# A change to a kernel

A Trainium2 kernel in raw Bass. Each change is traced through the code before it is run; then its result is given, and at the end why.

## The inputs

From the reference program:

~~~python
kernel_name = 'mk_flamingo_gated_d4_seqx_r8_2fc57e'
~~~

The reference program's inputs, by name, type and shape:

~~~text
x: float32 [4, 512, 128]
ctx_1024: float32 [4, 154, 128]
fside_Bx16xSxS2_0: float32 [4, 16, 512, 154]
mask_1x1xSxS2_ik0: int32 [1, 1, 512, 154]
g_xattn: float32 [4]
g_ffn: float32 [4]
L0_xattn_Wq: float32 [128, 128]
L0_xattn_Wk: float32 [128, 128]
L0_xattn_Wv: float32 [128, 128]
L0_xattn_Wo: float32 [128, 128]
L0_xattn_W1: float32 [512, 128]
L0_xattn_b1: float32 [512]
L0_xattn_W2: float32 [128, 512]
L0_xattn_b2: float32 [128]
L0_xattn_g1: float32 [128]
L0_xattn_be1: float32 [128]
L0_xattn_g2: float32 [128]
L0_xattn_be2: float32 [128]
L0_ffn_Wr: float32 [128, 8]
L0_ffn_W1: float32 [8, 128, 512]
L0_ffn_W3: float32 [8, 128, 512]
L0_ffn_W2: float32 [8, 512, 128]
L1_xattn_W_Q: float32 [128, 1024]
L1_xattn_W_K: float32 [128, 1024]
L1_xattn_W_V: float32 [128, 1024]
L1_xattn_W_O: float32 [1024, 128]
L1_ffn_router_w: float32 [16, 128]
L1_ffn_router_bias: float32 [16]
L1_ffn_up_proj: float32 [16, 128, 64]
L1_ffn_gate_proj: float32 [16, 128, 64]
L1_ffn_down_proj: float32 [16, 64, 128]
L1_ffn_sh_gate: float32 [128, 128]
L1_ffn_sh_up: float32 [128, 128]
L1_ffn_sh_down: float32 [128, 128]
L2_xattn_Wq: float32 [128, 128]
L2_xattn_bq: float32 [128]
L2_xattn_Wk: float32 [128, 128]
L2_xattn_bk: float32 [128]
L2_xattn_Wv: float32 [128, 128]
L2_xattn_bv: float32 [128]
L2_xattn_Wo: float32 [128, 128]
L2_xattn_bo: float32 [128]
L2_ffn_Wr: float32 [8, 128]
L2_ffn_W1: float32 [8, 128, 512]
L2_ffn_W2: float32 [8, 512, 128]
L3_xattn_Wk: float32 [128, 128]
L3_xattn_Wv: float32 [128, 128]
L3_xattn_bv: float32 [128]
L3_xattn_Wq: float32 [128, 128]
L3_xattn_bq: float32 [128]
L3_xattn_Wo: float32 [128, 128]
L3_xattn_bo: float32 [128]
L3_ffn_ln1_w: float32 [128]
L3_ffn_ln1_b: float32 [128]
L3_ffn_q_w: float32 [128, 128]
L3_ffn_q_b: float32 [128]
L3_ffn_k_w: float32 [128, 128]
L3_ffn_k_b: float32 [128]
L3_ffn_v_w: float32 [128, 128]
L3_ffn_v_b: float32 [128]
L3_ffn_o_w: float32 [128, 128]
L3_ffn_o_b: float32 [128]
L3_ffn_ln2_w: float32 [128]
L3_ffn_ln2_b: float32 [128]
L3_ffn_router_w: float32 [128, 16]
L3_ffn_fc1_w: float32 [16, 128, 512]
L3_ffn_fc1_b: float32 [16, 512]
L3_ffn_fc2_w: float32 [16, 512, 128]
L3_ffn_fc2_b: float32 [16, 128]
~~~

## The kernel

This version passes the check below. Parts that the changes do not touch are left out, as marked.

~~~python
from contextlib import ExitStack, contextmanager
import numpy as np
import concourse.bass as bass
from concourse import mybir
ALU = mybir.AluOpType
ACT = mybir.ActivationFunctionType
F32 = mybir.dt.float32
I32 = mybir.dt.int32
AX_X = mybir.AxisListType.X
P = 128
B, S, D = 4, 512, 128
NT = B * S // P
TB = S // P
S2 = 154
KM_, KR = 128, S2 - 128
H = 16
HG = 4
# ... lines 18 to 30 left out
    parts = {
        "ident": (p == f) * 1.0,
        "ones": np.ones((P, P)),
        "earlier": (p < f) * 1.0,
        "first": (p == 0) * np.ones((1, P)),
        "head8": (p // 8 == np.arange(16)[None]) * (1 / np.sqrt(8.0)),
# ... lines 37 to 48 left out
    at, cols = 0, []
# ... lines 50 to 55 left out
ROWS = ["L0_xattn_g2", "L0_xattn_be2", "L0_xattn_b2", "L2_xattn_bv", "L2_xattn_bo", "L3_xattn_bv", "L3_xattn_bo",
        "L3_ffn_v_b", "L3_ffn_o_b"]
COLS = ["L0_xattn_g1", "L0_xattn_be1", "L2_xattn_bq", "L2_xattn_bk", "L3_xattn_bq", "L3_ffn_q_b", "L3_ffn_k_b",
        "L3_ffn_ln1_w", "L3_ffn_ln1_b", "L3_ffn_ln2_w", "L3_ffn_ln2_b"]
class Tally:
    def __init__(self, per, i=0):
        self.per, self.i, self.k = per, i, 0
# ... lines 63 to 66 left out
    def end(self):
        assert self.k == self.per, (self.k, self.per)
class Own:
    def __init__(self, eng, sem, base=0):
        self.eng, self.sem, self.base, self.i, self.per, self.k = eng, sem, base, 0, 0, 0
# ... lines 72 to 76 left out
    def loop(self, i, per):
        self.base, self.k, self.i, self.per = self.base + self.k, 0, i, per
    def end(self, count):
        assert self.k == self.per, (self.k, self.per)
        self.base, self.i, self.k, self.per = self.base + count * self.per, 0, 0, 0
class Model:
    def __init__(self):
        self.last_sems, self.now_sems = [], []
# ... lines 85 to 87 left out
    def sem(s):
        m.now_sems.append(nc.alloc_semaphore(f"{name}_{s}"))
        return m.now_sems[-1]
# ... lines 91 to 97 left out
def ln_stats_vector(nc, dve, own, stats, tmp, src, var_ready, std_ready, std_count=1):
# ... lines 99 to 116 left out
def attention(nc, m, c):
    nm, dv, tiles, mode = c["name"], c["dv"], c["tiles"], c["mode"]
    W = dv + 1
    n = len(tiles)
    KB = H * dv // P
    OB = 1 if dv == 8 else HG
    OH = H // OB
    NM = 1 + -(-KB // GH) + 2 * (-(-KB // 4)) + n * -(-KB // 4)
    NTT = NG + n * (HG + 1)
    with ExitStack() as ctx:
        sb = lambda s, shape: ctx.enter_context(nc.sbuf_tensor(f"{nm}_{s}", shape, F32))
        ps = lambda s, shape: ctx.enter_context(nc.psum_tensor(f"{nm}_{s}", shape, F32))
        sem = ctx.enter_context(stage(nc, m, nm))
        stats, ln = sb("stats", [P, NT, 6]), sb("ln", [P, 9, NT])
        xn, xnT = sb("xn", [P, TB, D]), sb("xnT", [P, TB * P])
        KT, KM = sb("KT", [P, KB, S2]), sb("KM", [P, H, S2])
        G = sb("G", [P, H, S2])
        NZ = TB if mode == "bias" else 2
        Z = sb("Z", [P, NZ, H, S2])
        Zr = sb("Zr", [P, 2, HG, RR])
        mask = sb("mask", [P, TB, S2]) if mode == "mask" else None
        mx = sb("mx", [P, 2, H])
        E, Er = sb("E", [P, 2, H, P]), sb("Er", [RR, 2, HG, P])
        V, Vr = sb("V", [P, H, W]), sb("Vr", [RR, HG, HG * W])
        On, rin, OT = sb("On", [P, H, dv]), sb("rin", [P, H, 1]), sb("OT", [P, KB, P])
# ... lines 142 to 147 left out
        psS, psT, psO = ps("psS", [P, 2, 512]), ps("psT", [P, 2, 512]), ps("psO", [P, 2, 512])
        psM, psY = ps("psM", [P, 512]), ps("psY", [P, 512])
# ... lines 150 to 154 left out
        s_full, s_free, t_full, t_free = sem("s_full"), sem("s_free"), sem("t_full"), sem("t_free")
        o_full, o_free, m_full, m_free = sem("o_full"), sem("o_free"), sem("m_full"), sem("m_free")
        y_full, y_free = sem("y_full"), sem("y_free")
        ctr_ready, z_ready = sem("ctr_ready"), sem("z_ready")
        block = ctx.enter_context(nc.Block())
        NY = n + (mode == "causal")
# ... lines 161 to 163 left out
        def _(sp):
            clear_last(m, sp)
            if mode == "mask":
                sp.dma_start(maski[:], m.mask.rearrange("(i p) k -> p i k", p=P)).then_inc(loaded, 16)
            if mode == "bias":
                for i in range(TB):
                    sp.dma_start(Z[:, i], m.bias[0, :, i * P:(i + 1) * P].rearrange("h p k -> p h k")).then_inc(bias_in[i], 16)
                with sp.Fori(0, B - 1) as b:
                    for i in range(TB):
                        sp.wait_ge(t_full, b * NTT + (NG + (i + 1) * (HG + 1)))
                        sp.dma_start(Z[:, i], m.bias[bass.ds(b + 1, 1), :, i * P:(i + 1) * P].rearrange(
                            "o h p k -> p (o h) k")).then_inc(bias_in[i], 16)
# ... lines 176 to 465 left out
def norm_transpose(nc, m, name, src, dst, w=None, b=None, router=None, turn=True):
    with ExitStack() as ctx:
        sb = lambda s, shape: ctx.enter_context(nc.sbuf_tensor(f"{name}_{s}", shape, F32))
        ps = lambda s, shape: ctx.enter_context(nc.psum_tensor(f"{name}_{s}", shape, F32))
        sem = ctx.enter_context(stage(nc, m, name))
        stats, ln = sb("stats", [P, NT, 6]), sb("ln", [P, 9, NT])
        psT = ps("psT", [P, NT // TB, 512])
        own_v, var_ready, std_ready = sem("own_v"), sem("var_ready"), sem("std_ready")
        x_ready, t_full, xt_ready = sem("x_ready"), sem("t_full"), sem("xt_ready")
        if router:
            r = Router(nc, sb, ps, sem, m, router)
        block = ctx.enter_context(nc.Block())
        @block.sync
        def _(sp):
            clear_last(m, sp)
        @block.scalar
        def _(act):
            act.wait_ge(var_ready, 1)
            nc.scalar.activation(ln[:, 8], ln[:, 7], ACT.Sqrt).then_inc(std_ready, 1)
            for c in range(NT // TB if turn else 0):
                act.wait_ge(t_full, c + 1)
                dst_t = m.XT[:, c * 512:(c + 1) * 512]
                if w is None:
                    nc.scalar.copy(dst_t, psT[:, c]).then_inc(xt_ready, 1)
                else:
                    nc.scalar.activation(dst_t, psT[:, c], ACT.Identity, bias=b, scale=w).then_inc(xt_ready, 1)
            if router:
                r.scalar(act)
        @block.tensor
        def _(pe):
            for t in range(NT if turn else 0):
                pe.wait_ge(x_ready, t + 1)
                last = pe.transpose(psT[:, t // TB, (t % TB) * P:(t % TB + 1) * P], dst[:, t], m.ident)
                if t % TB == TB - 1:
                    last.then_inc(t_full, 1)
            if router:
                r.tensor(pe, xt_ready)
        @block.vector
        def _(dve):
            own = Own(dve, own_v)
            ln_stats_vector(nc, dve, own, stats, ln, src, var_ready, std_ready)
            with dve.Fori(0, NT) as t:
                nc.vector.tensor_scalar(dst[:, bass.ds(t, 1), :], src[:, bass.ds(t, 1), :], ln[:, 0, bass.ds(t, 1)],
                                        ln[:, 1, bass.ds(t, 1)], ALU.subtract, ALU.mult).then_inc(x_ready, 1)
            if router:
                r.vector(dve, own)
class Router:
    def __init__(self, nc, sb, ps, sem, m, c):
        self.nc, self.m, self.c = nc, m, c
        E = c["E"]
        self.psL = ps("psL", [P, NT, E])
        self.psC = ps("psC", [P, 2, 512])
        self.L, self.eq, self.rank = sb("logits", [P, NT, E]), sb("eq", [P, NT, E]), sb("rank", [P, NT, E])
        self.hot = sb("hot", [P, 2, NT, E])
        self.v = sb("rv", [P, 12, NT])
        self.pos, self.run = sb("pos", [P, 2, NT, E]), sb("run", [P, 2, NT, E])
        self.l_ready, self.diff_ready, self.exp_ready = sem("l_ready"), sem("diff_ready"), sem("exp_ready")
        self.hot_ready, self.c_ready = sem("hot_ready"), sem("c_ready")
# ... lines 524 to 541 left out
        last = nc.scalar.activation(v[:, 3], v[:, 2], ACT.Exp)
# ... lines 543 to 547 left out
        E, kind, L, eq, rank, hot = c["E"], c["kind"], self.L, self.eq, self.rank, self.hot
        wide = lambda a: a.unsqueeze(2).broadcast_to([P, NT, E])
        order = m.const["rank%d" % E].unsqueeze(1).broadcast_to([P, NT, E])
        def step(ins):
            own.done(ins)
            own.wait()
# ... lines 554 to 625 left out
        nc, E = self.nc, self.c["E"]
# ... lines 627 to 643 left out
def experts(nc, m, name, c):
    EB, split, J = c["w1"].shape[0], c.get("split", 1), c["w1"].shape[2] // P
    C = NT // TB
    U = min(2, EB)
# ... lines 648 to 650 left out
        sb = lambda s, shape: ctx.enter_context(nc.sbuf_tensor(f"{name}_{s}", shape, F32))
        ps = lambda s, shape: ctx.enter_context(nc.psum_tensor(f"{name}_{s}", shape, F32))
        sem = ctx.enter_context(stage(nc, m, name))
# ... lines 654 to 662 left out
        y_full, y_free, part = sem("y_full"), sem("y_free"), sem("part")
        block = ctx.enter_context(nc.Block())
# ... lines 665 to 674 left out
        def _(sp):
            clear_last(m, sp)
            for u in range(U):
                load(sp, lambda a: a[u], u)
            if EB > U:
                with sp.Fori(0, EB // U - 1) as i:
                    for u in range(U):
                        sp.wait_ge(y_full, i * (U * C) + ((u + 1) * C + 2))
                        load(sp, lambda a: a[bass.ds(i * U + (U + u), 1)].rearrange(
                            "o p f -> p (o f)" if len(a.shape) == 3 else "o p j f -> p (o j) f"), u)
# ... lines 685 to 791 left out
        sb = lambda s, shape: ctx.enter_context(nc.sbuf_tensor(f"{name}_{s}", shape, F32))
        ps = lambda s, shape: ctx.enter_context(nc.psum_tensor(f"{name}_{s}", shape, F32))
        sem = ctx.enter_context(stage(nc, m, name))
# ... lines 795 to 800 left out
        psT, psA, psY = ps("psT", [P, 2, 512]), ps("psA", [P, 2, 512]), ps("psY", [P, 2, 512])
        psB = ps("psB", [P, 2, 512]) if glu else None
        w_in, x_in = [sem(f"w_in{u}") for u in range(U)], [sem(f"x_in{u}") for u in range(U)]
        stored = [sem("stored0"), sem("stored1")]
        scattered, gathered, before = m.scattered, m.gathered, c["before"]
        t_full, t_free = sem("t_full"), sem("t_free")
        a_full, a_free = sem("a_full"), sem("a_free")
        b_full, b_free = (sem("b_full"), sem("b_free")) if glu else (a_full, a_free)
        y_full, y_free, summed = sem("y_full"), sem("y_free"), sem("summed")
        block = ctx.enter_context(nc.Block())
# ... lines 811 to 984 left out
        block = ctx.enter_context(nc.Block())
        @block.sync
        def _(sp):
            clear_last(m, sp)
        @block.vector
        def _(dve):
            own = Own(dve, own_v)
            if w is not None:
                own.done(nc.vector.tensor_tensor(src[:], src[:], w.unsqueeze(1).broadcast_to([P, NT, D]), ALU.mult))
                own.wait()
                own.done(nc.vector.tensor_tensor(src[:], src[:], b.unsqueeze(1).broadcast_to([P, NT, D]), ALU.add))
                own.wait()
            nc.vector.scalar_tensor_tensor(m.X[:], src[:], m.gate(gate), m.X[:], ALU.mult, ALU.add)
def single_head(nc, m):
    nm, w = "L3x", m.w
    SC = 1.0 / float(np.sqrt(np.float32(D)))
    with ExitStack() as ctx:
        sb = lambda s, shape: ctx.enter_context(nc.sbuf_tensor(f"{nm}_{s}", shape, F32))
        ps = lambda s, shape: ctx.enter_context(nc.psum_tensor(f"{nm}_{s}", shape, F32))
        sem = ctx.enter_context(stage(nc, m, nm))
        stats, ln = sb("stats", [P, NT, 6]), sb("ln", [P, 9, NT])
        xn, xnT, ctm = sb("xn", [P, TB, D]), sb("xnT", [P, 512]), sb("ctm", [P, S2])
        KT, G, V, Vr = sb("KT", [P, S2]), sb("G", [P, S2]), sb("V", [P, D]), sb("Vr", [KR, D])
        bqr, nmx, rs, rin = sb("bqr", [P, P]), sb("nmx", [P, TB]), sb("rs", [P, TB]), sb("rin", [P, TB])
        nms = sb("nms", [P, TB])
        pr = sb("pr", [P, TB, S2])
        PT, PTr, OT = sb("PT", [P, 512]), sb("PTr", [KR, 512]), sb("OT", [P, 512])
        psX, psK, psS = ps("psX", [P, 512]), ps("psK", [P, 512]), ps("psS", [P, 2, 512])
        psP, psPr, psO, psY = ps("psP", [P, 512]), ps("psPr", [P, 512]), ps("psO", [P, 512]), ps("psY", [P, 512])
        own_v, var_ready, std_ready = sem("own_v"), sem("var_ready"), sem("std_ready")
        xn_ready, x_full, xt_done, k_full, k_done = sem("xn_ready"), sem("x_full"), sem("xt_done"), sem("k_full"), sem("k_done")
        s_full, m_ready, e_ready, p_ready = sem("s_full"), sem("m_ready"), sem("e_ready"), sem("p_ready")
        p_full, pt_done, o_full, ot_done, y_full, y_done = (
            sem("p_full"), sem("pt_done"), sem("o_full"), sem("ot_done"), sem("y_full"), sem("y_done"))
        block = ctx.enter_context(nc.Block())
        @block.sync
        def _(sp):
            clear_last(m, sp)
# ... lines 1023 to 1045 left out
        def _(pe):
            with pe.Fori(0, B) as b:
# ... lines 1048 to 1055 left out
                pe.matmul(psK[0:KR, 288:288 + D], m.ones[0:1, 0:KR], m.row("L3_xattn_bv"), start=False, stop=True,
                          skip_group_check=True).then_inc(k_full, 1)
# ... lines 1058 to 1081 left out
        def _(dve):
# ... lines 1083 to 1085 left out
            with dve.Fori(0, B) as b:
# ... lines 1087 to 1092 left out
                nc.vector.tensor_copy(ctm[:], m.ctxT[:, bass.ds(b, 1), :].rearrange("p o k -> p (o k)")).then_inc(xn_ready, 1)
                dve.wait_ge(s_full, b * TB + TB)
# ... lines 1095 to 1097 left out
                nc.vector.tensor_scalar(nms[:], nmx[:], -SC, None, ALU.mult).then_inc(m_ready, 1)
# ... lines 1099 to 1104 left out
                dve.wait_ge(y_full, b + 1)
                x = m.X[:, bass.ds(b * TB, TB), :].rearrange("p t d -> p (t d)")
                nc.vector.scalar_tensor_tensor(x, psY[:], m.gate(3), x, ALU.mult, ALU.add).then_inc(y_done, 1)
                dve.wait_ge(y_done, b + 1)
                own.end(B)
def self_attention(nc, m, d):
    nm, w = "L3s", m.w
    BF = mybir.dt.bfloat16
# ... lines 1113 to 1122 stand in the diff
            C = NT // TB
            ps = ctx.enter_context(nc.psum_tensor(f"{nm}_psP", [P, 2, 512], F32))
            psV = ctx.enter_context(nc.psum_tensor(f"{nm}_psV", [P, 2, 512], F32))
            parts = sb("parts", [P, 2, 3, NT * P], BF)
# ... lines 1127 to 1129 left out
            r_ready, mid_ready, lo_ready = sem("r_ready"), sem("mid_ready"), sem("lo_ready")
            v_full, v_done, stored = sem("v_full"), sem("v_done"), sem("stored")
# ... lines 1132 to 1151 left out
            def _(act):
                act.wait_ge(qb_ready, 1)
                for k in range(2):
                    for c in range(C):
# ... lines 1156 to 1160 left out
                        if k == 0:
                            nc.scalar.activation(full[:, n % 2], ps[:, n % 2], ACT.Identity, scale=SC, bias=qb[:]).then_inc(f_ready, 1)
                        else:
                            nc.scalar.activation(full[:, n % 2], ps[:, n % 2], ACT.Identity, bias=m.col("L3_ffn_k_b")).then_inc(f_ready, 1)
                        act.wait_ge(f_ready, n + 1)
                        nc.scalar.copy(parts[:, k, 0, cs], full[:, n % 2]).then_inc(hi_ready, 1)
                        act.wait_ge(r_ready, n + 1)
# ... lines 1168 to 1179 stand in the diff
                        cs = slice(c * 512, (c + 1) * 512)
                        dve.wait_ge(hi_ready, n + 1)
                        if n >= 2:
                            dve.wait_ge(lo_ready, n - 1)
                        nc.vector.tensor_tensor(rest[:, n % 2], full[:, n % 2], parts[:, k, 0, cs], ALU.subtract).then_inc(r_ready, 1)
                        dve.wait_ge(mid_ready, n + 1)
                        nc.vector.tensor_tensor(parts[:, k, 2, cs], rest[:, n % 2], parts[:, k, 1, cs], ALU.subtract).then_inc(lo_ready, 1)
# ... lines 1187 to 1362 stand in the diff
                own.done(nc.vector.memset(onesb[:], 1.0))
                own.done(nc.vector.tensor_copy(identb[:], m.ident))
# ... lines 1365 to 1381 stand in the diff
                    own.wait()
                    own.done(nc.vector.tensor_tensor(mr[:, 1], mr[:, 0], mparts[:, :, 0], ALU.subtract))
                    own.wait()
# ... lines 1385 to 1415 stand in the diff
    w = m.w
    def share(E, split):
        return lambda i, U, u, q, t: m.comb[:, t, bass.ds(i * (U * split) + (u * split + q), 1)]
# ... lines 1419 to 1422 left out
    experts(nc, m, "L0h", dict(w1=d["L0_xattn_W1"].unsqueeze(0), w2=d["L0_xattn_W2"].unsqueeze(0), act=ACT.Gelu,
                               b1=d["L0_xattn_b1"].unsqueeze(0), b2=lambda i, U, u: m.row("L0_xattn_b2"),
                               dst=m.X1, share=lambda *a: m.ones[:, 0:1]))
# ... lines 1426 to 1430 left out
    routed_experts(nc, m, "L0f", dict(w1=d["L0_ffn_W1"], w3=d["L0_ffn_W3"], w2=d["L0_ffn_W2"], act=ACT.Silu, rows=m.XN,
                                      U=2, chunks=[3, 2], before=0))
# ... lines 1433 to 1438 left out
    experts(nc, m, "L1s", dict(w1=d["L1_ffn_sh_gate"], w3=d["L1_ffn_sh_up"], w2=d["L1_ffn_sh_down"], act=ACT.Silu,
                               dst=m.X, share=lambda *a: m.gate(5)))
    experts(nc, m, "L1f", dict(w1=d["L1_ffn_gate_proj"], w3=d["L1_ffn_up_proj"], w2=d["L1_ffn_down_proj"], act=ACT.Silu,
                               dst=m.X, share=share(16, 2), split=2))
# ... lines 1443 to 1458 left out
    m.slots_in, m.slots_out = m.slots3, nc.dram_tensor("results3", (16 * CAP3, D), F32).ap()
    routed_experts(nc, m, "L3f", dict(w1=d["L3_ffn_fc1_w"], w2=d["L3_ffn_fc2_w"], b1=d["L3_ffn_fc1_b"], b2=d["L3_ffn_fc2_b"],
                                      act=ACT.Gelu, rows=m.X1, scale=m.col("L3_ffn_ln2_w"), bias=m.col("L3_ffn_ln2_b"),
# ... lines 1462 to 1467 stand in the diff
    "fside_Bx16xSxS2_0": lambda a: a,
    "mask_1x1xSxS2_ik0": lambda a: a.reshape(S, S2),
    "g_xattn": lambda a: a.reshape(1, 4),
# ... lines 1471 to 1481 left out
    "L1_ffn_down_proj": lambda a: a.reshape(8, P, 1, D),
    "L1_ffn_sh_gate": lambda a: a.T.reshape(1, D, P), "L1_ffn_sh_up": lambda a: a.T.reshape(1, D, P),
    "L1_ffn_sh_down": lambda a: a.T.reshape(1, P, 1, D),
# ... lines 1485 to 1491 stand in the diff
    "L3_ffn_fc2_b": lambda a: a.reshape(16, 1, D),
}
KEPT = ["L0_xattn_Wk", "L0_xattn_Wv", "L0_xattn_Wq", "L0_xattn_Wo",
# ... lines 1495 to 1498 left out
def setup(nc, ctx, m, d):
    sb = lambda s, shape: ctx.enter_context(nc.sbuf_tensor(s, shape, F32))
    m.X, m.XN, m.X1, m.XT = (sb(s, [P, NT, D]) for s in ("X", "XN", "X1", "XT"))
# ... lines 1502 to 1505 left out
    for name, (at, w) in CONST.items():
        m.const[name] = const[:, at:at + w]
    m.ident, m.ones, m.first, m.rest = (m.const[k] for k in ("ident", "ones", "first", "rest"))
    m.head8, m.head64 = m.const["head8"], m.const["head64"]
    m.causal = [m.const["causal%d" % i] for i in range(TB)]
    rows, cols = sb("rows", [P, len(ROWS), D]), sb("cols", [P, len(COLS)])
# ... lines 1512 to 1526 left out
    for k in KEPT:
        shape = list(d[k].shape)
# ... lines 1529 to 1533 left out
    with nc.Block() as block:
# ... lines 1535 to 1550 left out
        def _(dve):
            nc.vector.memset(zeros[:], 0.0).then_inc(zeros_ready, 1)
        @block.gpsimd
        def _(pool):
            pool.wait_ge(zeros_ready, 1)
            for table in (m.slots0, m.slots3):
                r = table.shape[0] * D // P // 512
                pool.dma_start(table.rearrange("(p r) d -> p (r d)", p=P).rearrange("p (r f) -> p r f", f=512),
                               zeros[:].unsqueeze(1).broadcast_to([P, r, 512])).then_inc(m.zeroed, 16)
        @block.scalar
        def _(act):
            act.dma_start(gates[:, 0:4], d["g_xattn"].broadcast_to([P, 4])).then_inc(gates_in, 16)
            act.dma_start(gates[:, 4:8], d["g_ffn"].broadcast_to([P, 4])).then_inc(gates_in, 16)
            act.wait_ge(gates_in, 32)
            nc.scalar.activation(gates[:], gates[:], ACT.Tanh).then_inc(tanh_done, 1)
            act.wait_ge(tanh_done, 1)
def program(nc, d, out, upto=99):
    m = Model()
    m.mask, m.bias = d["mask_1x1xSxS2_ik0"], d["fside_Bx16xSxS2_0"]
    with ExitStack() as ctx:
# ... lines 1571 to 1573 left out
        stored = ctx.enter_context(nc.semaphore("stored"))
        with nc.Block() as block:
            @block.sync
            def _(sp):
                sp.dma_start(out.rearrange("t p d -> p t d"), res[:]).then_inc(stored, 16)
                sp.wait_ge(stored, 16)
def kernel(**inputs):
    import concourse.bacc as bacc
    from concourse.bass_utils import run_bass_kernel_spmd
    nc = bacc.Bacc("TRN2", target_bir_lowering=False, num_devices=1)
# ... lines 1584 to 1590 stand in the diff
        d[k] = nc.dram_tensor("in_" + k, a.shape, mybir.dt.from_np(a.dtype), kind="ExternalInput").ap()
    out = nc.dram_tensor("out", (NT, P, D), F32, kind="ExternalOutput").ap()
    program(nc, d, out)
    r = run_bass_kernel_spmd(nc, [arrays], core_ids=[0])
    return r.results[0]["out"].reshape(B, S, D)
~~~

## The check

Each version is built for the chip and then run in the instruction-level simulator with its race detector on. The run must end, and the outputs must be finite and agree with the reference within bounds. A version can fail by a data race, a semaphore race, a deadlock, NaN or inf, wrong values, a read of memory that it has not written, or a refusal by the build. The simulator fills memory that was never written with NaN and refuses most reads of bytes that still belong to an earlier tile.

## Change 1, to the kernel above

~~~diff
--- before.py
+++ after.py
@@ -1113,10 +1113,13 @@
     DH = D // H
     TR = 9 * DH
     SC = 1.0 / float(np.sqrt(8.0))
-    parts_d = nc.dram_tensor("qk_parts", (2, 3, P, NT * P), BF).ap()
-    max_d = nc.dram_tensor("max_parts", (B, 3, H, S), BF).ap()
+    q_parts = nc.dram_tensor("q_parts", (3, 3, P, NT * P), BF).ap()
+    k_parts = nc.dram_tensor("k_parts", (3, P, NT * P), BF).ap()
+    max_parts = nc.dram_tensor("max_parts", (B * HG, 3, HG, S), BF).ap()
     with ExitStack() as ctx0:
-        V = ctx0.enter_context(nc.sbuf_tensor(f"{nm}_V", [P, NT, H, DH + 1], F32))
+        VW = H * (DH + 1) + 24
+        V = ctx0.enter_context(nc.sbuf_tensor(f"{nm}_V", [P, NT, VW], F32))
+        Vh = V[:, :, 0:H * (DH + 1)].rearrange("p t (h d) -> p t h d", d=DH + 1)
         with ExitStack() as ctx:
             sb = lambda s, shape, dt=F32: ctx.enter_context(nc.sbuf_tensor(f"{nm}_{s}", shape, dt))
             sem = ctx.enter_context(stage(nc, m, nm))
@@ -1168,12 +1171,13 @@
                         nc.scalar.copy(parts[:, k, 1, cs], rest[:, n % 2]).then_inc(mid_ready, 1)
                 for c in range(C):
                     act.wait_ge(v_full, c + 1)
-                    nc.scalar.copy(V[:, c * TB:(c + 1) * TB, :, 0:DH],
+                    nc.scalar.copy(Vh[:, c * TB:(c + 1) * TB, :, 0:DH],
                                    psV[:, c % 2].rearrange("p (t h d) -> p t h d", h=H, d=DH)).then_inc(v_done, 1)
             @block.vector
             def _(dve):
                 nc.vector.tensor_scalar(qb[:], m.col("L3_ffn_q_b"), SC, None, ALU.mult).then_inc(qb_ready, 1)
-                nc.vector.memset(V[:, :, :, DH:DH + 1], 1.0)
+                nc.vector.memset(Vh[:, :, :, DH:DH + 1], 1.0)
+                nc.vector.memset(V[:, :, H * (DH + 1):VW], 0.0)
                 for k in range(2):
                     for c in range(C):
                         n = k * C + c
@@ -1187,176 +1191,229 @@
             @block.sync
             def _(sp):
                 clear_last(m, sp)
-                for k in range(2):
-                    sp.wait_ge(lo_ready, (k + 1) * C)
-                    sp.dma_start(parts_d[k].rearrange("s p t -> p s t"), parts[:, k]).then_inc(stored, 16)
-                sp.wait_ge(stored, 32)
+                sp.wait_ge(lo_ready, C)
+                for i in range(3):
+                    sp.dma_start(q_parts[i].rearrange("j p t -> p j t"), parts[:, 0, i:i + 1].broadcast_to([P, 3, NT * P])
+                                 ).then_inc(stored, 16)
+                sp.wait_ge(lo_ready, 2 * C)
+                sp.dma_start(k_parts.rearrange("s p t -> p s t"), parts[:, 1]).then_inc(stored, 16)
+                sp.wait_ge(stored, 64)
         with ExitStack() as ctx:
             sb = lambda s, shape, dt=F32: ctx.enter_context(nc.sbuf_tensor(f"{nm}_{s}", shape, dt))
             ps = lambda s, shape: ctx.enter_context(nc.psum_tensor(f"{nm}_{s}", shape, F32))
             sem = ctx.enter_context(stage(nc, m, nm))
-            QS, KS = sb("QS", [TR + 3, 2, H, S], BF), sb("KS", [TR + 3, 2, H, S], BF)
+            QS, KS = sb("QS", [TR + 3, 4, HG, S], BF), sb("KS", [TR + 3, 4, HG, S], BF)
             identb, trilb, triub = sb("identb", [P, P], BF), sb("trilb", [P, P], BF), sb("triub", [P, P], BF)
-            onesb = sb("onesb", [3, H, S], BF)
-            mx, mr = sb("mx", [P, TB, H]), sb("mr", [P, 2, TB, H])
-            mparts = sb("mparts", [P, TB, 3, H], BF)
-            MT = sb("MT", [3 * H, S], BF)
-            E = sb("E", [P, 2, TB, S])
-            On, rin, OT = sb("On", [P, TB, H, DH]), sb("rin", [P, TB, 1]), sb("OT", [P, S])
-            psS, psT, psO, psM = ps("psS", [P, 2, 512]), ps("psT", [P, 3, 512]), ps("psO", [P, 2, 512]), ps("psM", [P, 512])
+            onesb = sb("onesb", [3, HG, S], BF)
+            mx, mr = sb("mx", [P, TB, HG]), sb("mr", [P, 2, TB, HG])
+            mparts = sb("mparts", [P, TB, 3, HG], BF)
+            MT = sb("MT", [3 * HG, 2, S], BF)
+            EO = {0: 0, 1: S, 3: 2 * S - P, 2: 2 * S}
+            EW = 2 * S + 2 * P
+            E = sb("E", [P, 2, HG, EW])
+            VW4 = 3 * (DH + 1) + 32
+            VG = sb("VG", [P, 2, TB, VW4])
+            OG, rin, OT = sb("OG", [P, S]), sb("rin", [P, TB, HG, 1]), sb("OT", [P, 2, S])
+            psS, psT, psO, psM = ps("psS", [P, 3, 512]), ps("psT", [P, 3, 512]), ps("psO", [P, 512]), ps("psM", [P, 512])
             own_v, const_ready = sem("own_v2"), sem("const_ready")
-            ones_in, stack_in, max_out, max_in = sem("ones_in"), [sem(f"stack_in{u}") for u in range(2)], sem("max_out"), sem("max_in")
+            ones_in, max_out, stack_in, max_in = sem("ones_in"), sem("max_out"), [sem(f"stack_in{u}") for u in range(4)], [sem("max_in0"), sem("max_in1")]
             s_full, s_free, t_full, t_free = sem("s_full"), sem("s_free"), sem("t_full"), sem("t_free")
-            o_full, o_free, m_full, m_free = sem("o_full"), sem("o_free"), sem("m_full"), sem("m_free")
-            mp_ready, on_done = sem("mp_ready"), sem("on_done")
+            mp_ready, tm_full, tm_done = sem("mp_ready"), sem("tm_full"), sem("tm_done")
+            vg_ready, av_full, og_done, to_full = sem("vg_ready"), sem("av_full"), sem("og_done"), sem("to_full")
+            rin_done, divided = sem("rin_done"), sem("divided")
+            ot_full, ot_done, y_full, y_done = sem("ot_full"), sem("ot_done"), sem("y_full"), sem("y_done")
             block = ctx.enter_context(nc.Block())
+            NGR = B * HG
             SG = [[3], [2, 0], [1]]
             TG = [[0], [1, 3], [2]]
-            ND = 18 * 16
+            ND = 4 * 16
             def place(group, width):
                 at, out = 0, []
                 for t in group:
                     out.append((t, at, width(t)))
                     at += width(t)
                 return out
-            def over_heads(eng, step):
-                step(0, 0)
-                with eng.Fori(0, (H - 2) // 2) as i:
-                    step(i * 2 + 1, 1)
-                    step(i * 2 + 2, 0)
-                step(H - 1, 1)
+            class At:
+                def __init__(self, i, r):
+                    self.i, self.r = i, r
+                    self.slot, self.par, self.hg, self.b = r % 4, r % 2, r % 4, i + r // 4
+                def __add__(self, k):
+                    return At(self.i, self.r + k)
+                def exists(self):
+                    return not isinstance(self.i, int) or 0 <= self.r < NGR
+                def n(self, per, add):
+                    return self.i * (4 * per) + (self.r * per + add)
+            def over_steps(eng, step, around=lambda i: None):
+                for g in range(-2, 2):
+                    step(At(0, g))
+                with eng.Fori(0, (NGR - 4) // 4) as i:
+                    around(i)
+                    for r in range(2, 6):
+                        step(At(i, r))
+                around(None)
+                for g in range(NGR - 2, NGR + 2):
+                    step(At(0, g))
             @block.sync
             def _(sp):
                 clear_last(m, sp)
-                def stacks(b):
-                    u, cols = b % 2, slice(b * S, (b + 1) * S)
+                def stacks(g):
+                    cols = bass.ds(g.b * S, S) if not isinstance(g.b, int) else slice(g.b * S, (g.b + 1) * S)
+                    heads = slice(g.hg * HG, (g.hg + 1) * HG)
+                    sp.dma_start(QS[0:TR, g.slot], q_parts.rearrange("i j (d h) t -> (i j d) h t", h=H)[:, heads, cols]
+                                 ).then_inc(stack_in[g.slot], 16)
                     for i in range(3):
-                        for j in range(3):
-                            rows = slice((3 * i + j) * DH, (3 * i + j + 1) * DH)
-                            for k, st, part in ((0, QS, i), (1, KS, j)):
-                                sp.dma_start(st[rows, u], parts_d[k, part].rearrange("(h d) t -> d h t", d=DH)[:, :, cols]
-                                             ).then_inc(stack_in[u], 16)
-                stacks(0)
-                stacks(1)
+                        sp.dma_start(KS[3 * i * DH:3 * (i + 1) * DH, g.slot],
+                                     k_parts.rearrange("s (d h) t -> (s d) h t", h=H)[:, heads, cols]
+                                     ).then_inc(stack_in[g.slot], 16)
+                def maxima_to(g):
+                    sp.wait_ge(tm_done, g.n(1, 1))
+                    at = max_parts[bass.ds(g.n(1, 0), 1)] if not isinstance(g.i, int) else max_parts[g.r:g.r + 1]
+                    sp.dma_start(at.rearrange("o s h t -> (o s h) t"), MT[:, g.par]).then_inc(max_out, 16)
+                    sp.wait_ge(max_out, g.n(16, 16))
+                    sp.dma_start(QS[TR:TR + 3, g.slot], at.rearrange("o s h t -> (o s) h t")).then_inc(max_in[g.par], 16)
+                for g in range(2):
+                    stacks(At(0, g))
                 sp.wait_ge(const_ready, 1)
-                for u in range(2):
+                for u in range(4):
                     sp.dma_start(KS[TR:TR + 3, u], onesb[:]).then_inc(ones_in, 16)
-                for b in range(B):
-                    sp.wait_ge(m_free, 1 + (1 if b == 0 else 1 + 3 * b - 2))
-                    sp.dma_start(max_d[b].rearrange("s h t -> (s h) t"), MT[:]).then_inc(max_out, 16)
-                    sp.wait_ge(max_out, 16 * (b + 1))
-                    sp.dma_start(QS[TR:TR + 3, b % 2], max_d[b]).then_inc(max_in, 16)
-                    if 1 <= b and b + 1 < B:
-                        sp.wait_ge(t_full, 3 * H * b)
-                        stacks(b + 1)
+                for g in range(2, 4):
+                    stacks(At(0, g))
+                maxima_to(At(0, 0))
+                with sp.Fori(0, (NGR - 4) // 4) as i:
+                    for r in range(4):
+                        maxima_to(At(i, r) + 1)
+                        sp.wait_ge(t_full, At(i, r).n(12, 12))
+                        stacks(At(i, r) + 4)
+                for g in range(NGR - 3, NGR):
+                    maxima_to(At(0, g))
+            @block.gpsimd
+            def _(pool):
+                with pool.Fori(0, B) as i:
+                    for r in range(4):
+                        g = At(i, r)
+                        pool.wait_ge(av_full, g.n(1, 1))
+                        nc.gpsimd.tensor_copy(VG[:, g.par], V[:, bass.ds(i * TB, TB), r * HG * (DH + 1):r * HG * (DH + 1) + VW4]
+                                              ).then_inc(vg_ready, 1)
             @block.tensor
             def _(pe):
-                pe.sem_inc(s_free, 2)
+                pe.sem_inc(s_free, 3)
                 pe.sem_inc(t_free, 3)
-                pe.sem_inc(o_free, 2)
-                pe.sem_inc(m_free, 1)
+                pe.sem_inc(av_full, 2)
+                pe.sem_inc(og_done, 1)
+                pe.sem_inc(to_full, 1)
+                pe.sem_inc(divided, 1)
                 pe.wait_ge(const_ready, 1)
-                def scores(b, h, par):
-                    g, u = h + b * H, b % 2
+                def scores(g, h):
+                    if h == 0:
+                        pe.wait_ge(stack_in[g.slot], g.b * ND + ND)
                     for k, group in enumerate(SG):
-                        pe.wait_ge(s_free, g * 3 + (k + 1))
-                        bank = (3 * par + k) % 2
+                        pe.wait_ge(s_free, g.n(12, 3 * h + k + 1))
                         tiles = place(group, lambda t: (t + 1) * P)
                         for n, (t, at, wd) in enumerate(tiles):
-                            pe.matmul(psS[:, bank, at:at + wd], QS[0:TR, u, hd(h), t * P:(t + 1) * P], KS[0:TR, u, hd(h), 0:wd],
+                            pe.matmul(psS[:, k, at:at + wd], QS[0:TR, g.slot, h, t * P:(t + 1) * P], KS[0:TR, g.slot, h, 0:wd],
                                       start=(n == 0), stop=False, skip_group_check=True)
-                            last = pe.matmul(psS[:, bank, at + wd - P:at + wd], identb[:], trilb[:], start=False,
+                            last = pe.matmul(psS[:, k, at + wd - P:at + wd], identb[:], trilb[:], start=False,
                                              stop=(n == len(tiles) - 1), skip_group_check=True)
                         last.then_inc(s_full, 1)
-                def shifted(b, h, par):
-                    g, u = h + b * H, b % 2
+                def shifted(g, h):
+                    if h == 0:
+                        pe.wait_ge(max_in[g.par], g.i * 32 + 16 * (g.r // 2 + 1))
                     for k, group in enumerate(TG):
-                        pe.wait_ge(t_free, g * 3 + (k + 1))
+                        pe.wait_ge(t_free, g.n(12, 3 * h + k + 1))
                         tiles = place(group, lambda t: (TB - t) * P)
                         for n, (t, at, wd) in enumerate(tiles):
-                            pe.matmul(psT[:, k, at:at + wd], KS[0:TR + 3, u, hd(h), t * P:(t + 1) * P], QS[0:TR + 3, u, hd(h), t * P:S],
+                            pe.matmul(psT[:, k, at:at + wd], KS[0:TR + 3, g.slot, h, t * P:(t + 1) * P], QS[0:TR + 3, g.slot, h, t * P:S],
                                       start=(n == 0), stop=False, skip_group_check=True)
                             last = pe.matmul(psT[:, k, at:at + P], identb[:], triub[:], start=False,
                                              stop=(n == len(tiles) - 1), skip_group_check=True)
                         last.then_inc(t_full, 1)
-                def values(b, h, par):
-                    g = h + b * H
-                    pe.wait_ge(t_free, g * 3 + 6)
-                    pe.wait_ge(o_free, g + 1)
-                    for i in range(TB):
-                        for j in range(i + 1):
-                            last = pe.matmul(psO[:, par, i * (DH + 1):(i + 1) * (DH + 1)], E[:, par, j, i * P:(i + 1) * P],
-                                             V[:, b * TB + j, hd(h)].rearrange("p o d -> p (o d)") if not isinstance(h, int) else V[:, b * TB + j, h],
-                                             start=(i == 0 and j == 0), stop=(i == TB - 1 and j == i), skip_group_check=True)
-                    last.then_inc(o_full, 1)
-                uses = [0]
-                def bank():
-                    uses[0] += 1
-                    pe.wait_ge(m_free, uses[0])
-                def turn_maxima(b):
-                    pe.wait_ge(mp_ready, b + 1)
-                    bank()
+                def values(g, j):
+                    if j == 0:
+                        pe.wait_ge(t_free, g.n(12, 15))
+                        pe.wait_ge(vg_ready, g.n(1, 1))
+                        pe.wait_ge(og_done, g.n(1, 1))
+                    for h in range(HG):
+                        last = pe.matmul(psO[32 * h:32 * h + 32, j * P:S], VG[:, g.par, j, h * (DH + 1):h * (DH + 1) + 32],
+                                         E[:, g.par, h, EO[j]:EO[j] + S - j * P], start=(j == 0), stop=(j == TB - 1),
+                                         skip_group_check=True)
+                    if j == TB - 1:
+                        last.then_inc(av_full, 1)
+                def turn_maxima(g):
+                    pe.wait_ge(mp_ready, g.n(1, 1))
+                    if not isinstance(g.i, int) or g.r >= 3:
+                        pe.wait_ge(divided, g.n(1, -2))
                     for t in range(TB):
-                        last = pe.transpose(psM[0:3 * H].bitcast(BF)[:, t * P:(t + 1) * P], mparts[:, t].rearrange("p s h -> p (s h)"), identb[:])
-                    last.then_inc(m_full, 1)
-                pe.wait_ge(stack_in[0], ND)
-                over_heads(pe, lambda h, par: scores(0, h, par))
-                turn_maxima(0)
-                pe.wait_ge(ones_in, 32)
+                        last = pe.transpose(psM[0:3 * HG].bitcast(BF)[:, t * P:(t + 1) * P], mparts[:, t].rearrange("p s h -> p (s h)"), identb[:])
+                    last.then_inc(tm_full, 1)
+                def turn_outputs(g):
+                    pe.wait_ge(og_done, g.n(1, 2))
+                    pe.wait_ge(tm_done, g.n(1, 4) if not isinstance(g.i, int) else min(g.r + 4, NGR))
+                    pe.wait_ge(divided, g.n(1, 1))
+                    for t in range(TB):
+                        last = pe.transpose(psM[:, t * P:(t + 1) * P], OG[:, t * P:(t + 1) * P], m.ident)
+                    last.then_inc(to_full, 1)
+                def step(g):
+                    for h in range(HG):
+                        if (g + 2).exists():
+                            scores(g + 2, h)
+                        if h == 1 and (g + 1).exists():
+                            turn_maxima(g + 1)
+                        if h == 2 and (g + -2).exists():
+                            turn_outputs(g + -2)
+                        if (g + -1).exists():
+                            values(g + -1, h)
+                        if g.exists():
+                            if isinstance(g.i, int) and g.r == 0 and h == 0:
+                                pe.wait_ge(ones_in, 64)
+                            shifted(g, h)
+                over_steps(pe, step)
                 for b in range(B):
-                    nxt = b + 1 < B
-                    if nxt:
-                        pe.wait_ge(stack_in[(b + 1) % 2], ND * ((b + 1) // 2 + 1))
-                    pe.wait_ge(max_in, 16 * (b + 1))
-                    def step(h, par):
-                        if nxt:
-                            scores(b + 1, h, par)
-                        shifted(b, h, par)
-                        if not (isinstance(h, int) and h == 0):
-                            values(b, h - 1 if isinstance(h, int) else h + (-1), 1 - par)
-                    over_heads(pe, step)
-                    values(b, H - 1, 1)
-                    if nxt:
-                        turn_maxima(b + 1)
-                    pe.wait_ge(o_free, (b + 1) * H + 2)
-                    bank()
+                    pe.wait_ge(divided, NGR + 1)
+                    if b == 0:
+                        pe.wait_ge(t_free, 12 * NGR + 3)
+                        pe.wait_ge(s_free, 12 * NGR + 3)
                     for t in range(TB):
-                        last = pe.transpose(psM[:, t * P:(t + 1) * P], On[:, t].rearrange("p h d -> p (h d)"), m.ident)
-                    last.then_inc(m_full, 1)
-                    bank()
+                        last = pe.transpose(psT[:, b % 2, t * P:(t + 1) * P], m.X1[:, b * TB + t], m.ident)
+                    last.then_inc(ot_full, 1)
+                    pe.wait_ge(ot_done, b + 1)
+                    if b >= 2:
+                        pe.wait_ge(y_done, b - 1)
                     for t in range(TB):
-                        o = psM[:, t * P:(t + 1) * P]
-                        pe.matmul(o, OT[:, t * P:(t + 1) * P], w["L3_ffn_o_w"][:], start=(t == 0), stop=False, skip_group_check=True)
+                        o = psS[:, b % 2, t * P:(t + 1) * P]
+                        pe.matmul(o, OT[:, b % 2, t * P:(t + 1) * P], w["L3_ffn_o_w"][:], start=(t == 0), stop=False, skip_group_check=True)
                         last = pe.matmul(o, m.ones[0:1, :], m.row("L3_ffn_o_b"), start=False, stop=(t == TB - 1), skip_group_check=True)
-                    last.then_inc(m_full, 1)
+                    last.then_inc(y_full, 1)
             @block.scalar
             def _(act):
-                uses = [0]
-                def bank():
-                    uses[0] += 1
-                    act.wait_ge(m_full, uses[0])
-                def turn_maxima(b):
-                    bank()
-                    if b >= 1:
-                        act.wait_ge(max_out, 16 * b)
-                    nc.scalar.copy(MT[:], psM[0:3 * H].bitcast(BF)[:, 0:S]).then_inc(m_free, 1)
-                turn_maxima(0)
+                def exponentials(g, h):
+                    if h == 0:
+                        act.wait_ge(av_full, g.n(1, 1))
+                    for k, group in enumerate(TG):
+                        act.wait_ge(t_full, g.n(12, 3 * h + k + 1))
+                        wd = sum((TB - t) * P for t in group)
+                        nc.scalar.activation(E[:, g.par, h, EO[group[0]]:EO[group[0]] + wd], psT[:, k, 0:wd], ACT.Exp
+                                             ).then_inc(t_free, 1)
+                def step(g):
+                    for h in range(HG):
+                        if h == 1 and (g + 1).exists():
+                            x = g + 1
+                            act.wait_ge(tm_full, x.n(1, 1))
+                            if not isinstance(x.i, int) or x.r >= 2:
+                                act.wait_ge(max_in[x.par], x.i * 32 + 16 * (x.r // 2))
+                            nc.scalar.copy(MT[:, x.par], psM[0:3 * HG].bitcast(BF)[:, 0:S]).then_inc(tm_done, 1)
+                        if h == 3 and (g + -1).exists():
+                            x = g + -1
+                            act.wait_ge(av_full, x.n(1, 3))
+                            act.wait_ge(to_full, x.n(1, 1))
+                            nc.scalar.copy(OG[:], psO[:]).then_inc(og_done, 1)
+                        if g.exists():
+                            exponentials(g, h)
+                over_steps(act, step)
                 for b in range(B):
-                    def step(h, par):
-                        g = h + b * H
-                        act.wait_ge(o_free, g + 1)
-                        for k, group in enumerate(TG):
-                            act.wait_ge(t_full, g * 3 + (k + 1))
-                            tiles = place(group, lambda t: (TB - t) * P)
-                            for t, at, wd in tiles:
-                                last = nc.scalar.activation(E[:, par, t, t * P:S], psT[:, k, at:at + wd], ACT.Exp)
-                            last.then_inc(t_free, 1)
-                    over_heads(act, step)
-                    if b + 1 < B:
-                        turn_maxima(b + 1)
-                    bank()
-                    nc.scalar.copy(OT[:], psM[:]).then_inc(m_free, 1)
-                    uses[0] += 1
+                    act.wait_ge(ot_full, b + 1)
+                    if b >= 2:
+                        act.wait_ge(y_full, b - 1)
+                    nc.scalar.copy(OT[:, b % 2], psT[:, b % 2]).then_inc(ot_done, 1)
             @block.vector
             def _(dve):
                 own = Own(dve, own_v)
@@ -1365,17 +1422,16 @@
                 own.done(nc.vector.tensor_copy(trilb[:], m.const["tril"]))
                 own.wait()
                 nc.vector.tensor_copy(triub[:], m.const["triu"]).then_inc(const_ready, 1)
-                def maxima(b, h, par):
-                    g = h + b * H
+                def maxima(g, h):
                     for k, group in enumerate(SG):
-                        dve.wait_ge(s_full, g * 3 + (k + 1))
+                        dve.wait_ge(s_full, g.n(12, 3 * h + k + 1))
                         for t, at, wd in place(group, lambda t: (t + 1) * P):
-                            last = nc.vector.tensor_reduce(mx[:, t, hd(h)], psS[:, (3 * par + k) % 2, at:at + wd], AX_X, ALU.max)
+                            last = nc.vector.tensor_reduce(mx[:, t, h:h + 1], psS[:, k, at:at + wd], AX_X, ALU.max)
                         last.then_inc(s_free, 1)
-                def cut_maxima(b):
-                    dve.wait_ge(s_free, (b + 1) * H * 3 + 2)
-                    if b >= 1:
-                        dve.wait_ge(m_full, 1 if b == 1 else 3 * (b - 1))
+                def cut_maxima(g):
+                    dve.wait_ge(s_free, g.n(12, 15))
+                    if not isinstance(g.i, int) or g.r >= 1:
+                        dve.wait_ge(tm_full, g.n(1, 0))
                     own.done(nc.vector.tensor_scalar(mr[:, 0], mx[:], -1.0, None, ALU.mult))
                     own.wait()
                     own.done(nc.vector.tensor_copy(mparts[:, :, 0], mr[:, 0]))
@@ -1385,31 +1441,35 @@
                     own.done(nc.vector.tensor_copy(mparts[:, :, 1], mr[:, 1]))
                     own.wait()
                     nc.vector.tensor_tensor(mparts[:, :, 2], mr[:, 1], mparts[:, :, 1], ALU.subtract).then_inc(mp_ready, 1)
-                    dve.wait_ge(mp_ready, b + 1)
-                def divide(b, h, par):
-                    g = h + b * H
-                    out = psO[:, par, 0:TB * (DH + 1)].rearrange("p (t d) -> p t d", d=DH + 1)
-                    dve.wait_ge(o_full, g + 1)
-                    dve.wait_ge(o_free, g + 2)
-                    nc.vector.reciprocal(rin[:], out[:, :, DH:DH + 1]).then_inc(on_done, 1)
-                    dve.wait_ge(on_done, g + 1)
-                    o = On[:, :, hd(h), :].rearrange("p t o d -> p t (o d)") if not isinstance(h, int) else On[:, :, h, :]
-                    nc.vector.tensor_tensor(o, out[:, :, 0:DH], rin[:].broadcast_to([P, TB, DH]), ALU.mult).then_inc(o_free, 1)
-                over_heads(dve, lambda h, par: maxima(0, h, par))
-                cut_maxima(0)
+                    dve.wait_ge(mp_ready, g.n(1, 1))
+                def divide(g):
+                    out = psM[:].rearrange("p (t h d) -> p t h d", t=TB, h=HG)
+                    dve.wait_ge(to_full, g.n(1, 2))
+                    dve.wait_ge(divided, g.n(1, 1))
+                    nc.vector.reciprocal(rin[:], out[:, :, :, DH:DH + 1]).then_inc(rin_done, 1)
+                    dve.wait_ge(rin_done, g.n(1, 1))
+                    rows = bass.ds(g.b * TB, TB) if not isinstance(g.b, int) else slice(g.b * TB, (g.b + 1) * TB)
+                    dst = m.X1[:, rows, g.hg * HG * DH:(g.hg + 1) * HG * DH].rearrange("p t (h d) -> p t h d", d=DH)
+                    nc.vector.tensor_tensor(dst, out[:, :, :, 0:DH], rin[:].broadcast_to([P, TB, HG, DH]), ALU.mult
+                                            ).then_inc(divided, 1)
+                def step(g):
+                    for h in range(HG):
+                        if (g + 2).exists():
+                            maxima(g + 2, h)
+                        if h == 3 and (g + -2).exists():
+                            divide(g + -2)
+                    if (g + 2).exists():
+                        cut_maxima(g + 2)
+                def around(i):
+                    if i is not None:
+                        own.loop(i, 16)
+                    else:
+                        own.end((NGR - 4) // 4)
+                over_steps(dve, step, around)
                 for b in range(B):
-                    def step(h, par):
-                        if b + 1 < B:
-                            maxima(b + 1, h, par)
-                        if not (isinstance(h, int) and h == 0):
-                            divide(b, h - 1 if isinstance(h, int) else h + (-1), 1 - par)
-                    over_heads(dve, step)
-                    divide(b, H - 1, 1)
-                    if b + 1 < B:
-                        cut_maxima(b + 1)
-                    dve.wait_ge(m_full, 3 * (b + 1) + (1 if b + 1 < B else 0))
+                    dve.wait_ge(y_full, b + 1)
                     x = m.XN[:, b * TB:(b + 1) * TB].rearrange("p t d -> p (t d)")
-                    nc.vector.tensor_tensor(x, x, psM[:], ALU.add).then_inc(m_free, 1)
+                    nc.vector.tensor_tensor(x, x, psS[:, b % 2], ALU.add).then_inc(y_done, 1)
 def hd(h):
     return slice(h, h + 1) if isinstance(h, int) else bass.ds(h, 1)
 def stage_list(nc, m, d, upto):
@@ -1462,6 +1522,8 @@
                                       U=4, chunks=[2], before=1))
 def _t(a):
     return a.T
+def _dh(a):
+    return a.reshape(a.shape[:-1] + (H, D // H)).swapaxes(-1, -2).reshape(a.shape)
 INPUTS = {
     "x": lambda a: a.reshape(NT, P, D),
     "ctx_1024": lambda a: a.transpose(2, 0, 1),
@@ -1485,7 +1547,7 @@
     "L2_xattn_Wq": _t, "L2_xattn_Wk": lambda a: a, "L2_xattn_Wv": lambda a: a, "L2_xattn_Wo": lambda a: a,
     "L2_ffn_Wr": _t, "L2_ffn_W1": lambda a: a, "L2_ffn_W2": lambda a: a.reshape(8, 4, P, D).transpose(0, 2, 1, 3),
     "L3_xattn_Wk": _t, "L3_xattn_Wv": _t, "L3_xattn_Wq": lambda a: a, "L3_xattn_Wo": _t,
-    "L3_ffn_q_w": lambda a: a, "L3_ffn_k_w": lambda a: a, "L3_ffn_v_w": lambda a: a, "L3_ffn_o_w": lambda a: a,
+    "L3_ffn_q_w": _dh, "L3_ffn_k_w": _dh, "L3_ffn_v_w": lambda a: a, "L3_ffn_o_w": lambda a: a,
     "L3_ffn_router_w": lambda a: a, "L3_ffn_fc1_w": lambda a: a,
     "L3_ffn_fc1_b": lambda a: a.reshape(16, 4, P).transpose(0, 2, 1),
     "L3_ffn_fc2_w": lambda a: a.reshape(16, 4, P, D).transpose(0, 2, 1, 3),
@@ -1584,7 +1646,8 @@
     arrays, d = {}, {}
     laid = {k: np.ascontiguousarray(f(np.asarray(inputs[k]))) for k, f in INPUTS.items()}
     laid["rows"] = np.stack([np.asarray(inputs[k]) for k in ROWS])
-    laid["cols"] = np.ascontiguousarray(np.stack([np.asarray(inputs[k]) for k in COLS], 1))
+    laid["cols"] = np.ascontiguousarray(np.stack(
+        [_dh(np.asarray(inputs[k])) if k in ("L3_ffn_q_b", "L3_ffn_k_b") else np.asarray(inputs[k]) for k in COLS], 1))
     laid["consts"] = CONSTS
     for k, a in laid.items():
         arrays["in_" + k] = a
~~~

### Trace

1. Hunks in diff order.
 - DRAM: `parts_d`/`max_d` become `q_parts` (3,3,P,2048), `k_parts` (3,P,2048) and `max_parts` (16,3,4,S).
 - V becomes 168 wide, with view `Vh` and a zeroed tail.
 - The stores become three broadcast q stores and one k store, 64 on `stored`.
 - The main stage is regrouped into 16 groups of 4 heads. It touches QS/KS (4 slots), E, VG, OG, OT, psS (3), psT (3), psO (1), psM (1) and many semaphores. GpSimd now copies V.
 - `_dh` permutes q/k weights and biases.

2. Are the stores complete and ordered? `sp.wait_ge(lo_ready, C)` follows parts 0, 1 and 2 of q, because each lo subtract waits on `mid_ready`, which follows hi. Four DMAs give 4×16 = 64, the awaited value. The source `[P,1,2048]` broadcast to `[P,3,2048]` repeats only a source, which is legal per the Trainium skill's DMA rules.

3. Do the stacked rows match? `_dh` sends h*8+d to d*16+h. In `(i j d)` the strides are 384T, 128T and 16T. Since 8·16T = 128T, they merge into 72 rows, and row 24i+8j+d is q part i. KS rows 24i+8s+d hold k part s. Every part pair meets once, as nine products. Both biases take the same permutation in `laid["cols"]`. The lines using the projections are left out; the permutation is on the last axis of both weight and bias.

4. Space. QS and KS shrink from 32 KiB to 16 KiB each and `onesb` from 16 to 4 KiB. E grows from 16 to 40 KiB, V by 1.5 KiB, and VG, OG, OT and MT by a few. The main stage shrinks. PSUM is 3+3+1+1 = 8 banks.

5. Step schedule: prologue g=-2..1, then `Fori(0,3)` with r=2..5 covers g=2..13, then the tail 14..17. Symbolic g+2 reaches 15 and g-2 starts at 0, so `exists` returning True there is correct. Slot, parity and hg depend on r alone because i moves by 4.

6. psS and psT tokens. Group use u = 12g+3h+k waits `s_free` ≥ u+1. With 3 preloaded, that means use u-3, the same bank k, was reduced. `t_free` is identical. First: u=0 needs 1 of 3. Last: u=191 needs 192, i.e. 189 completions.

7. Slot loading. Slot g%4 receives 64 per visit; PE waits `g.b*ND + ND`, 64 for g=0..3 and 256 for g=12..15. Reload of g+4 waits `t_full` ≥ 12g+12, all shifted matmuls of g; the scores of g were earlier in TensorE's order, which the skill's PSUM page says completes in issue order. `maxima_to(g+1)` overwrites rows 72..74 last used by g-3, already waited for. The ones DMAs total 64 and PE waits 64 before its first 75-row read.

8. Can MT or `max_in` be confused? For x, Scalar waits 32i+16·(r//2) on the parity semaphore: x=2 gives 16, x=7 gives 48, x=15 gives 112. These count all earlier loads of that parity, so MT's DMA read is past. Shifted waits one more. `max_out` has one DMA in flight.

9. psM is shared. At PE step g: `turn_maxima(g+1)` waits `divided` ≥ g-1, meaning divide(g-3) is done, the last output turned. `turn_outputs(g-2)` waits `tm_done` ≥ g+2, so the maxima of g+1 have been copied out. Before step 2 there are no outputs: does turn_maxima(1) overwrite bytes Scalar still reads? `shifted(0,0)` comes before it and waits `max_in[0]` ≥ 16, reached only after `tm_done`. The next `turn_outputs` likewise awaits tm copies, capped at 16 in the tail.

10. Deadlock over steps, g=5. Scalar: exp(5,0), copy MT 6, exps, then OG copy of group 4 at h=3, which waits `av_full` ≥ 7 and `to_full` ≥ 5. PE issues values(4,3) before shifted(5,3), and turn_outputs(3) at h=2, so both arrive. turn_outputs(3) needs `og_done` ≥ 5, copied at Scalar step 4. Vector reduces group 7, divides 3 (`to_full` ≥ 5), then cuts 7, waiting `tm_full` ≥ 7, issued by PE at h=1. PE needs nothing later than these. Prologue: scores(0) at step -2, cut(0), turn_maxima(0) at step -1. Tail: step 16 issues values(15); Scalar's step 16 copies it after turn_outputs(14); step 17 turns 15; divide(15) brings `divided` to 17, the final wait.

11. E and values. Tile offsets 0, 512, 896 and 1024 with lengths 512, 384, 128 and 256 fill 1280 exactly and agree with psT's [1,3] packing. Overwriting E waits `av_full` ≥ g+1 after a preload of 2: values(g-2) done. values reads after `t_free` ≥ 12g+15, all exponentials done.

12. psO quadrants: output `psO[32*h:32*h+32, j*P:S]` starts at 0/32/64/96, M=32. `start=(j==0)` clears the bank for just that quadrant, so four open groups in one bank are independent, as the Trainium skill states for zero regions. j=0 covers all 512 columns, so later narrower matmuls accumulate onto written bytes. Reuse waits `og_done` ≥ g+1, the previous copy.

13. VG bounds: 3·9+32 = 59 = VW4; the last slice ends 108+59 = 167 ≤ 168. Columns 144..167 are zeroed, so the 23 extra rows per head are finite and unread. GpSimd touches only SBUF, and `av_full` ≥ g+1 guards the parity.

14. Divide: after the transpose, column 32h+d of each tile; the sum is at d=8, matching `out[:, :, :, DH:DH+1]`. One PSUM input, with `rin` in SBUF guarded by `rin_done`. Output lands at hg·32+8h+d, the original head order expected by `L3_ffn_o_w`. Whether X1 is otherwise live lies in left-out lines; the printed L3f rows use is later.

15. `own.loop(i, 16)`: `cut_maxima` has four `own.done` calls, four times per trip, so 16; `own.end(3)` asserts that. mparts overwriting waits `tm_full` ≥ g.

16. Output projection: psT and psS reuse wait 195 = 3+192. b alternates banks; `ot_done`, `y_done` ≥ b-1 and `y_full` ≥ b-1 guard psT, psS and OT.

17. Preloads: could an engine's increment land before PE's on `og_done` or `divided`? Scalar's first OG copy waits `av_full` ≥ 3, after PE's `sem_inc` lines; Vector's first divide waits `to_full` ≥ 2. Both follow.

18. Weighing: no fault was found. The riskiest access is the quadrant-packed `psO` accumulation together with psM's alternating users; the `og_done`, `tm_done` and `divided` waits close it. Residual risk sits in unseen projection lines and X1's liveness. The forecast is a pass.

Verdict before the run: it passes the check (chance of passing: 86 in 100).

### Result

The version passed the check.

## Why change 1 passed

A near version was refused by the build:

~~~text
AssertionError: Cannot rearrange SBTensorHandle or PSumTensorHandle across different partitions
  line 1508, in stage_list: self_attention(nc, m, d)
  line 1251, in self_attention: @block.sync
  line 1274, in _: maxima_to(At(0, 0))
  line 1265, in maxima_to: sp.dma_start(QS[TR + k:TR + k + 1, g.slot].rearrange("o h t -> (o h) t"), MT[k * HG:(k + 1) * HG, g.par]
~~~

From that version to this one (the hunks that bear on the fault; 6 others are left out):

~~~diff
--- before.py
+++ after.py
@@ -1114,5 +1114,7 @@
     TR = 9 * DH
     SC = 1.0 / float(np.sqrt(8.0))
-    parts_d = nc.dram_tensor("qk_parts", (2, 3, P, NT * P), BF).ap()
+    q_parts = nc.dram_tensor("q_parts", (3, 3, P, NT * P), BF).ap()
+    k_parts = nc.dram_tensor("k_parts", (3, P, NT * P), BF).ap()
+    max_parts = nc.dram_tensor("max_parts", (B * HG, 3, HG, S), BF).ap()
     with ExitStack() as ctx0:
         VW = H * (DH + 1) + 24
@@ -1212,5 +1217,5 @@
             psS, psT, psO, psM = ps("psS", [P, 3, 512]), ps("psT", [P, 3, 512]), ps("psO", [P, 512]), ps("psM", [P, 512])
             own_v, const_ready = sem("own_v2"), sem("const_ready")
-            ones_in, stack_in, max_in = sem("ones_in"), [sem(f"stack_in{u}") for u in range(4)], [sem("max_in0"), sem("max_in1")]
+            ones_in, max_out, stack_in, max_in = sem("ones_in"), sem("max_out"), [sem(f"stack_in{u}") for u in range(4)], [sem("max_in0"), sem("max_in1")]
             s_full, s_free, t_full, t_free = sem("s_full"), sem("s_free"), sem("t_full"), sem("t_free")
             mp_ready, tm_full, tm_done = sem("mp_ready"), sem("tm_full"), sem("tm_done")
@@ -1254,15 +1259,17 @@
                 def stacks(g):
                     cols = bass.ds(g.b * S, S) if not isinstance(g.b, int) else slice(g.b * S, (g.b + 1) * S)
+                    heads = slice(g.hg * HG, (g.hg + 1) * HG)
+                    sp.dma_start(QS[0:TR, g.slot], q_parts.rearrange("i j (d h) t -> (i j d) h t", h=H)[:, heads, cols]
+                                 ).then_inc(stack_in[g.slot], 16)
                     for i in range(3):
-                        for j in range(3):
-                            rows = slice((3 * i + j) * DH, (3 * i + j + 1) * DH)
-                            for k, st, part in ((0, QS, i), (1, KS, j)):
-                                sp.dma_start(st[rows, g.slot], parts_d[k, part].rearrange("(h d) t -> d h t", d=DH)[
-                                    :, g.hg * HG:(g.hg + 1) * HG, cols]).then_inc(stack_in[g.slot], 16)
+                        sp.dma_start(KS[3 * i * DH:3 * (i + 1) * DH, g.slot],
+                                     k_parts.rearrange("s (d h) t -> (s d) h t", h=H)[:, heads, cols]
+                                     ).then_inc(stack_in[g.slot], 16)
                 def maxima_to(g):
                     sp.wait_ge(tm_done, g.n(1, 1))
-                    for k in range(3):
-                        sp.dma_start(QS[TR + k:TR + k + 1, g.slot].rearrange("o h t -> (o h) t"), MT[k * HG:(k + 1) * HG, g.par]
-                                     ).then_inc(max_in[g.par], 16)
+                    at = max_parts[bass.ds(g.n(1, 0), 1)] if not isinstance(g.i, int) else max_parts[g.r:g.r + 1]
+                    sp.dma_start(at.rearrange("o s h t -> (o s h) t"), MT[:, g.par]).then_inc(max_out, 16)
+                    sp.wait_ge(max_out, g.n(16, 16))
+                    sp.dma_start(QS[TR:TR + 3, g.slot], at.rearrange("o s h t -> (o s) h t")).then_inc(max_in[g.par], 16)
                 for g in range(2):
                     stacks(At(0, g))
@@ -1311,5 +1318,5 @@
                 def shifted(g, h):
                     if h == 0:
-                        pe.wait_ge(max_in[g.par], g.i * 96 + 48 * (g.r // 2 + 1))
+                        pe.wait_ge(max_in[g.par], g.i * 32 + 16 * (g.r // 2 + 1))
                     for k, group in enumerate(TG):
                         pe.wait_ge(t_free, g.n(12, 3 * h + k + 1))
@@ -1393,5 +1400,5 @@
                             act.wait_ge(tm_full, x.n(1, 1))
                             if not isinstance(x.i, int) or x.r >= 2:
-                                act.wait_ge(max_in[x.par], x.i * 96 + 48 * (x.r // 2))
+                                act.wait_ge(max_in[x.par], x.i * 32 + 16 * (x.r // 2))
                             nc.scalar.copy(MT[:, x.par], psM[0:3 * HG].bitcast(BF)[:, 0:S]).then_inc(tm_done, 1)
                         if h == 3 and (g + -1).exists():
~~~

The maxima must move from 12 partitions of `MT[:, g.par]` (part × head) to three partitions of QS, with the four heads along the free axis. The near version did this in one DMA per part. It reshaped the SBUF side with `QS[TR + k:TR + k + 1, g.slot].rearrange("o h t -> (o h) t")`, which folds the partition axis `o` together with the free axis `h`. The message states the rule, that such a handle cannot be rearranged across different partitions, and the traceback ends at that line.

This version reshapes only the DRAM tensor: `at.rearrange("o s h t -> (o s h) t")` receives 12 rows, and `"o s h t -> (o s) h t"` gives three rows matching `QS[TR:TR + 3, g.slot]`, which is only sliced.

The detour adds a read after a write in DRAM, which a shared queue does not order by the Trainium skill's DMA page. `sp.wait_ge(max_out, g.n(16, 16))` orders it, and each group has its own row of `max_parts`. One load per group replaces three, so the `max_in` counts fall from 48 to 16 per group, and from 96 to 32 per trip, in both PE and Scalar waits.

On a chip. No chip run of this version is shown, and a pass in the simulator leaves that open.

The trace in hindsight. The forecast was right, but "unread" in step 13 holds only for the divide: `nc.scalar.copy(OG[:], psO[:])` and the transposes of OG read the 23 extra rows too, which is safe because they are finite. Step 8 came nearest to the deciding place: it recounted `max_in` (16, 48 and 112 for groups 2, 7 and 15) and saw one `max_out` DMA in flight. It did not ask whether the reshape between 12 and 3 partitions is legal on an SBUF handle, the point on which the near version was refused. Steps 9 to 12 do close the other real risks: psM's alternating users, the E offsets and the four quadrants of psO. Steps 3 and 14 rested partly on left-out lines, the projections and X1's other users; the passing run settles both for the simulator. Step 15 rested partly on the left-out lines of `Own`, its `done` and `wait`; the assertion in `end` is printed.

To carry over. When a change moves data by DMA between a partition layout and a free-axis layout, check each `rearrange` on an SBUF handle for a group that joins the partition axis to a free axis. If the move goes through DRAM instead, check that a completion wait stands between the store and the load.
